# A change to a kernel

A Trainium2 kernel in Tile for eight cores. Each change is traced through the code before it is run; then its result is given, and at the end why.

## The reference

~~~python
import numpy as np
import jax
import jax.numpy as jnp
def _softmax(x, axis=-1):
    return jax.nn.softmax(x, axis=axis)
def _gelu(x):
    return jax.nn.gelu(x, approximate=True)
def _silu(x):
    return jax.nn.silu(x)
def _sigmoid(x):
    return jax.nn.sigmoid(x)
def _layernorm(x, axis=-1, eps=1e-05):
    m = jnp.mean(x, axis=axis, keepdims=True)
    v = jnp.var(x, axis=axis, keepdims=True)
    return (x - m) / jnp.sqrt(v + eps)
def _scatter_add(tgt, idx, src, axis=0):
    return tgt.at[idx].add(src)
def _segment_sum(src, seg, n):
    return jax.ops.segment_sum(src, seg, n)
kernel_name = 'mk_prb_d1_jaxref_r8_c8433b'
def setup_float32(seed: int=0):
    np.random.seed(seed)
    _w = jnp.asarray
    def _L0_attn_setup():
        import jax, jax.numpy as jnp
        import numpy as np
        import math
        B, SEQ, DIM, HEADS = (1, 256, 256, 8)
        L_INIT = 0.8 - 0.6 * math.exp(-0.3 * 1)
        EPS = 1e-06
        key = jax.random.key(0)
        ks = jax.random.split(key, 9)
        x = jax.random.normal(ks[0], (B, SEQ, DIM), jnp.float32)
        l_q1 = jax.random.normal(ks[1], (HEADS,), jnp.float32) * 0.1
        l_k1 = jax.random.normal(ks[2], (HEADS,), jnp.float32) * 0.1
        l_q2 = jax.random.normal(ks[3], (HEADS,), jnp.float32) * 0.1
        l_k2 = jax.random.normal(ks[4], (HEADS,), jnp.float32) * 0.1
        s = 1.0 / math.sqrt(DIM)
        wq = jax.random.normal(ks[5], (2 * DIM, DIM), jnp.float32) * s
        wk = jax.random.normal(ks[6], (2 * DIM, DIM), jnp.float32) * s
        wv = jax.random.normal(ks[7], (DIM, DIM), jnp.float32) * s
        wo = jax.random.normal(ks[8], (DIM, DIM), jnp.float32) * s
        return {'x': x, 'l_q1': l_q1, 'l_k1': l_k1, 'l_q2': l_q2, 'l_k2': l_k2, 'wq': wq, 'wk': wk, 'wv': wv, 'wo': wo}
    _L0_attn_in = _L0_attn_setup()
    def _L0_ffn_setup():
        import jax, jax.numpy as jnp
        import numpy as np
        TOP_K = 4
        key = jax.random.key(0)
        ks = jax.random.split(key, 8)
        B, S, D, E, H, HS = (2, 256, 256, 16, 128, 512)
        scaled = lambda k, shape, fan: jax.random.normal(k, shape, jnp.float32) * fan ** (-0.5)
        return {'x': jax.random.normal(ks[0], (B, S, D), jnp.float32), 'w_router': scaled(ks[1], (D, E), D), 'we1': scaled(ks[2], (E, D, H), D), 'we3': scaled(ks[3], (E, D, H), D), 'we2': scaled(ks[4], (E, H, D), H), 'ws1': scaled(ks[5], (D, HS), D), 'ws3': scaled(ks[6], (D, HS), D), 'ws2': scaled(ks[7], (HS, D), HS)}
    _L0_ffn_in = _L0_ffn_setup()
    _d = {'L0_attn_x': _L0_attn_in['x'], 'L0_attn_l_q1': _L0_attn_in['l_q1'], 'L0_attn_l_k1': _L0_attn_in['l_k1'], 'L0_attn_l_q2': _L0_attn_in['l_q2'], 'L0_attn_l_k2': _L0_attn_in['l_k2'], 'L0_attn_wq': _L0_attn_in['wq'], 'L0_attn_wk': _L0_attn_in['wk'], 'L0_attn_wv': _L0_attn_in['wv'], 'L0_attn_wo': _L0_attn_in['wo'], 'L0_ffn_w_router': _L0_ffn_in['w_router'], 'L0_ffn_we1': _L0_ffn_in['we1'], 'L0_ffn_we3': _L0_ffn_in['we3'], 'L0_ffn_we2': _L0_ffn_in['we2'], 'L0_ffn_ws1': _L0_ffn_in['ws1'], 'L0_ffn_ws3': _L0_ffn_in['ws3'], 'L0_ffn_ws2': _L0_ffn_in['ws2']}
    _x0 = _d['L0_attn_x']
    _d['L0_attn_x'] = jax.random.normal(jax.random.fold_in(jax.random.key(0), 1), (4, 1024, 256), dtype=_x0.dtype)
    del _x0
    return _d
def reference_float32(L0_attn_x, L0_attn_l_q1, L0_attn_l_k1, L0_attn_l_q2, L0_attn_l_k2, L0_attn_wq, L0_attn_wk, L0_attn_wv, L0_attn_wo, L0_ffn_w_router, L0_ffn_we1, L0_ffn_we3, L0_ffn_we2, L0_ffn_ws1, L0_ffn_ws3, L0_ffn_ws2):
    def _L0_attn_ref(x, l_q1, l_k1, l_q2, l_k2, wq, wk, wv, wo):
        import jax, jax.numpy as jnp
        import numpy as np
        import math
        B, SEQ, DIM, HEADS = (1, 256, 256, 8)
        L_INIT = 0.8 - 0.6 * math.exp(-0.3 * 1)
        EPS = 1e-06
        b, s, d = x.shape
        nh = HEADS
        lmbda = jnp.exp(jnp.sum(l_q1 * l_k1)) - jnp.exp(jnp.sum(l_q2 * l_k2)) + L_INIT
        q = jnp.einsum('bsd,od->bso', x, wq)
        k = jnp.einsum('bsd,od->bso', x, wk)
        v = jnp.einsum('bsd,od->bso', x, wv)
        def split_heads(t):
            return t.reshape(b, s, nh, -1).transpose(0, 2, 1, 3)
        q, k, v = map(split_heads, (q, k, v))
        def prep(t):
            dh = t.shape[-1] // 2
            t = t.reshape(b, nh, s, 2, dh)
            return t.transpose(0, 1, 3, 2, 4).reshape(b, nh * 2, s, dh)
        q, k = (prep(q), prep(k))
        dh = q.shape[-1]
        scores = jnp.einsum('bhqd,bhkd->bhqk', q, k) / math.sqrt(dh)
        causal = jnp.triu(jnp.full((s, s), -jnp.inf, dtype=scores.dtype), 1)
        attn = jax.nn.softmax((scores + causal[None, None]).astype(jnp.float32), axis=-1).astype(scores.dtype)
        attn = attn[:, :nh] - attn[:, nh:] * lmbda
        out = jnp.einsum('bhqk,bhkd->bhqd', attn, v)
        dv = out.shape[-1]
        o = out.reshape(b, nh, s, nh, dv // nh)
        o32 = o.astype(jnp.float32)
        o = (o32 * jax.lax.rsqrt(jnp.mean(o32 * o32, axis=-1, keepdims=True) + EPS)).astype(o.dtype)
        o = o.reshape(b, nh, s, dv) * (1.0 - L_INIT)
        o = o.transpose(0, 2, 1, 3).reshape(b, s, nh * dv)
        return jnp.einsum('bsd,od->bso', o, wo)
    def _L0_ffn_ref(x, w_router, we1, we3, we2, ws1, ws3, ws2):
        import jax, jax.numpy as jnp
        import numpy as np
        TOP_K = 4
        B, S, D = x.shape
        T = B * S
        E = w_router.shape[1]
        xt = x.reshape(T, D)
        probs = jax.nn.softmax(xt @ w_router, axis=-1)
        top_w, top_i = jax.lax.top_k(probs, TOP_K)
        top_w = top_w / jnp.sum(top_w, axis=-1, keepdims=True)
        cw = jnp.zeros((T, E), xt.dtype).at[jnp.arange(T)[:, None], top_i].add(top_w)
        g = jax.nn.silu(jnp.einsum('td,edh->teh', xt, we1)) * jnp.einsum('td,edh->teh', xt, we3)
        g = g * cw[:, :, None]
        moe_out = jnp.einsum('teh,ehd->td', g, we2)
        shared = jax.nn.silu(xt @ ws1) * (xt @ ws3) @ ws2
        k = TOP_K
        out = shared / (k + 1) + moe_out * (k / (k + 1))
        return out.reshape(B, S, D)
    x = L0_attn_x
    xn = _layernorm(x, axis=-1)
    x = x + _L0_attn_ref(xn, L0_attn_l_q1, L0_attn_l_k1, L0_attn_l_q2, L0_attn_l_k2, L0_attn_wq, L0_attn_wk, L0_attn_wv, L0_attn_wo) + _L0_ffn_ref(xn, L0_ffn_w_router, L0_ffn_we1, L0_ffn_we3, L0_ffn_we2, L0_ffn_ws1, L0_ffn_ws3, L0_ffn_ws2)
    return x
_drawn_inputs = setup_float32
def setup_float32(seed=0):
    import zlib
    import numpy as np
    out = dict(_drawn_inputs(seed))
    spreads = {}
    factors = {'L0_attn_l_k2': 8.0}
    for name, (base, spread) in spreads.items():
        noise = np.random.default_rng([zlib.crc32(name.encode()), seed]).standard_normal(out[name].shape)
        drawn = base * np.exp(spread * noise) if base else spread * noise
        out[name] = jnp.asarray(drawn.astype(out[name].dtype))
    for name, factor in factors.items():
        out[name] = (out[name] * factor).astype(out[name].dtype)
    return out
def setup_inputs():
    return {k: jnp.asarray(v).astype(jnp.bfloat16) for k, v in setup_float32(0).items()}
def reference(**inputs):
    out = reference_float32(**{k: v.astype(jnp.float32) for k, v in inputs.items()})
    return jax.tree.map(lambda v: v.astype(jnp.bfloat16), out)
~~~

## The kernel

This version passes the check below. Parts that the changes do not touch are left out, as marked.

~~~python
import math
import ml_dtypes
import numpy as np
import concourse.bass as bass
import concourse.tile as tile
from concourse import mybir
BF = mybir.dt.bfloat16
F32 = mybir.dt.float32
ALU = mybir.AluOpType
ACT = mybir.ActivationFunctionType
AX = mybir.AxisListType
PSUM = bass.MemoryType.PSUM
L_INIT = 0.8 - 0.6 * math.exp(-0.3 * 1)
def input_shard_spec():
    return {"L0_attn_x": (("core_a", "core_b"), None, None)}
def kernel(tc, ins, outs):
    nc = tc.nc
    out = outs[0]
    x = ins["L0_attn_x"]
    wq, wk, wv, wo = (ins["L0_attn_" + n] for n in ("wq", "wk", "wv", "wo"))
    w_r, we1, we3, we2, ws1, ws3, ws2 = (
        ins["L0_ffn_" + n] for n in ("w_router", "we1", "we3", "we2", "ws1", "ws3", "ws2")
# ... lines 23 to 27 left out
    with contextlib.ExitStack() as es:
        cst = es.enter_context(tc.tile_pool(name="cst", bufs=1))
        wrk = es.enter_context(tc.tile_pool(name="wrk", bufs=2))
        ps2 = es.enter_context(tc.tile_pool(name="ps2", bufs=2, space=PSUM))
        ps1 = es.enter_context(tc.tile_pool(name="ps1", bufs=1, space=PSUM))
        drm = es.enter_context(tc.tile_pool(name="drm", bufs=1, space=bass.MemoryType.DRAM))
        E_ = mybir.EngineType
        es.enter_context(
            tc.manual_schedule(engines={E_.PE, E_.Activation, E_.DVE, E_.Pool, E_.SP})
        )
        warm = cst.tile([128, 512], BF, name="warm")
        nc.vector.memset(warm[:], 1.0)
        x_all = cst.tile([128, 8, 256], BF, name="x_all")
        xv = x.rearrange("o (k p) d -> p (o k) d", p=128)
        ident = cst.tile([128, 128], BF, name="ident")
        w_sb = {n: cst.tile([128, k, 256], BF, name="w" + n) for n, k in (("k", 2), ("q", 2), ("v", 1))}
        w_sb["o"] = cst.tile([128, 2, 2, 128], BF, name="wo")
        x_own = cst.tile([128, 4, 256], BF, name="x_own")
        wr_sb = cst.tile([128, 2, 16], BF, name="wr_sb")
        lv = cst.tile([128, 4, 8], BF, name="lv")
        w1s = cst.tile([128, 2, 512], BF, name="w1s")
        w3s = cst.tile([128, 2, 512], BF, name="w3s")
        w1 = [cst.tile([128, 4, 2, 128], BF, name=f"w1_{g}") for g in range(4)]
        w3 = [cst.tile([128, 4, 2, 128], BF, name=f"w3_{g}") for g in range(4)]
        w2 = cst.tile([128, 20, 256], BF, name="w2")
# ... lines 53 to 60 left out
        sqd = cst.tile([128, 1], F32, name="sqd")
# ... lines 62 to 97 left out
        ones = cst.tile([128, 128], BF, name="ones")
        nc.gpsimd.memset(ones[:], 1.0)
        V = cst.tile([128, 8, 4, 33], BF, name="V")
        nc.gpsimd.memset(V[:, :, :, 32:33], 1.0)
        lp = cst.tile([128, 2, 8], F32, name="lp")
        epl = cst.tile([128, 1], F32, name="epl")
        nc.gpsimd.memset(epl[:], 1e-5)
        pw = ps1.tile([128, 512], F32, name="pw", tag="acc")
        for _ in range(7):
            nc.tensor.matmul(pw[:], lhsT=warm[:, 0:128], rhs=warm[:], start=True, stop=True)
        def tr_into(pt, srcs):
            for i, s in enumerate(srcs):
                nc.tensor.transpose(pt[:, i], s, ident[:])
        mv = cst.tile([128, 8, 2], F32, name="mv")
        rs = cst.tile([128, 8], F32, name="rs")
        nm = cst.tile([128, 8], F32, name="nm")
        nmr = cst.tile([128, 8], F32, name="nmr")
        xn = cst.tile([128, 8, 256], BF, name="xn")
        TG = ((0, 2), (2, 4), (4, 8))
        xnT = [cst.tile([128, 2, b1 - b0, 128], BF, name=f"xnT{b0}") for b0, b1 in TG]
        ve = cst.tile([128, 8], F32, name="ve")
        sd = cst.tile([128, 8], F32, name="sd")
        sts = cst.tile([128, 8, 6], F32, name="sts")
        def bn(i0, n):
            for i in range(i0, i0 + n):
                nc.vector.bn_stats(out=sts[:, i], in_=x_all[:, i])
                if i > i0:
                    nc.vector.bn_aggr(out=mv[:, i - 1], in_=sts[:, i - 1])
            nc.vector.bn_aggr(out=mv[:, i0 + n - 1], in_=sts[:, i0 + n - 1])
        def ln_a(b0, b1, root=True):
            hs = slice(b0, b1)
            nc.vector.tensor_scalar(out=ve[:, hs], in0=mv[:, hs, 1], scalar1=1e-5, scalar2=None, op0=ALU.add)
            if root:
                nc.scalar.activation(out=sd[:, hs], in_=ve[:, hs], func=ACT.Sqrt)
            nc.vector.tensor_scalar(out=nm[:, hs], in0=mv[:, hs, 0], scalar1=-1.0, scalar2=None, op0=ALU.mult)
        def ln_b(b0, b1):
            hs = slice(b0, b1)
            nc.vector.reciprocal(out=rs[:, hs], in_=sd[:, hs])
            nc.vector.tensor_tensor(out=nmr[:, hs], in0=nm[:, hs], in1=rs[:, hs], op=ALU.mult)
        sx = cst.tile([128, 4], F32, name="sx")
        ss = cst.tile([128, 4], F32, name="ss")
        jk = cst.tile([128, 256], BF, name="jk")
        def stat_sum():
            for i in range(4):
                nc.scalar.activation(out=jk[:], in_=x_all[:, 4 + i], func=ACT.Copy, accum_out=sx[:, i : i + 1])
            nc.gpsimd.tensor_scalar(out=nm[:, 4:8], in0=sx[:], scalar1=-1.0 / 256, scalar2=None, op0=ALU.mult)
        def stat_sq(i):
            nc.scalar.activation(
                out=jk[:], in_=x_all[:, 4 + i], func=ACT.Square, bias=nm[:, 4 + i : 5 + i],
                accum_out=ss[:, i : i + 1],
            )
        def xn_(i, eng):
            eng.tensor_scalar(
                out=xn[:, i], in0=x_all[:, i], scalar1=rs[:, i : i + 1], scalar2=nmr[:, i : i + 1],
                op0=ALU.mult, op1=ALU.add,
            )
        def xn_tr(t, tag):
            b0, b1 = TG[t]
            pt = ps1.tile([128, 2 * (b1 - b0), 128], BF, name="pxt", tag=tag, bufs=3 if tag == "h" else 1)
            tr_into(pt, [xn[:, i, c::2] for i in range(b0, b1) for c in range(2)])
            return lambda ev: ev(
                out=xnT[t][:].rearrange("p c k t -> p k c t"), in_=pt[:].rearrange("p (k c) t -> p k c t", c=2)
            )
# ... lines 161 to 176 left out
        wkT = cst.tile([128, 2, 2, 128], BF, name="wkT")
        wqT = cst.tile([128, 2, 2, 128], BF, name="wqT")
        wvT = cst.tile([128, 2, 128], BF, name="wvT")
        woT = cst.tile([128, 2, 2, 128], BF, name="woT")
        xn_tr(0, "h")(nc.vector.tensor_copy)
        pkt = ps2.tile([128, 2, 8, 128], BF, name="pkt", tag="S")
# ... lines 183 to 187 left out
        QT = cst.tile([128, 2, 1024], BF, name="QT")
        KT = cst.tile([128, 2, 1024], BF, name="KT")
        def proj(n, t, js, tag):
            dst, wT = (KT, wkT) if n == "k" else (QT, wqT)
            b0, b1 = TG[t]
            nt = (b1 - b0) * 128
            pk = ps1.tile([128, len(js), nt], F32, name="pk", tag=tag, bufs=3 if tag == "h" else 1)
            for j in js:
                for c in range(2):
                    nc.tensor.matmul(
                        pk[:, j - js[0]], lhsT=wT[:, c, j], rhs=xnT[t][:, c].rearrange("p k t -> p (k t)"),
                        start=(c == 0), stop=(c == 1),
                    )
            return lambda ev: ev(out=dst[:, js[0] : js[-1] + 1, b0 * 128 : b1 * 128], in_=pk[:])
        def proj_v(t, tag):
            b0, b1 = TG[t]
            pv = ps1.tile([128, b1 - b0, 128], F32, name="pv", tag=tag, bufs=3 if tag == "h" else 1)
            for i in range(b1 - b0):
                for c in range(2):
                    nc.tensor.matmul(pv[:, i], lhsT=xnT[t][:, c, i], rhs=wvT[:, c], start=(c == 0), stop=(c == 1))
            return lambda ev: ev(
                out=V[:, b0:b1, :, 0:32], in_=pv[:].rearrange("p i (h d) -> p i h d", d=32)
            )
# ... lines 211 to 216 left out
        xnO = [cst.tile([128, 2, 2, 128], BF, name=f"xnO{g}") for g in range(2)]
        def own(t):
            g, i0 = ((0, 0), (0, 1), (1, 0))[t]
            n = (1, 1, 2)[t]
            nc.vector.tensor_copy(
                out=xnO[g][:, :, i0 : i0 + n].unsqueeze(3),
                in_=xnT[t][:].rearrange("p c (i s) t -> p c i s t", s=2)[:, :, :, bass.ds(parv, 1), :],
            )
        G = [[cst.tile([128, 256], BF, name=f"G{e}_{g}") for g in range(2)] for e in range(20)]
        cwb = {(h, g): cst.tile([128, 8, 256], BF, name=f"cwb{h}_{g}") for g in range(2) for h in range(2)}
        def ffn_h(e, g, hp=None):
            if hp is None:
                hp = ps1.tile([128, 2, 256], F32, name="hp", tag="h", bufs=3)
            xo_ = xnO[g][:].rearrange("p c k t -> p c (k t)")
            for i, (w, ws) in enumerate(((w1, w1s), (w3, w3s))):
                for c in range(2):
                    lw = ws[:, c, e * 128 : e * 128 + 128] if e < 4 else w[(e - 4) // 4][:, (e - 4) % 4, c]
                    nc.tensor.matmul(hp[:, i], lhsT=lw, rhs=xo_[:, c], start=(c == 0), stop=(c == 1))
            return hp
        g0s = {}
        def ffn_act(e, g, hp, silu=False):
            th = wrk.tile([128, 256], BF, name="th", bufs=6)
            a = th if silu else wrk.tile([128, 256], BF, name="a", bufs=6)
            def s0():
                if silu:
                    nc.scalar.activation(out=th[:], in_=hp[:, 0], func=ACT.Silu)
                else:
                    nc.scalar.activation(out=th[:], in_=hp[:, 0], func=ACT.Tanh, scale=0.5)
            def s1():
                if not silu:
                    nc.vector.scalar_tensor_tensor(
                        out=a[:], in0=th[:], scalar=1.0, in1=hp[:, 0], op0=ALU.add, op1=ALU.mult
                    )
            def s2():
                if e < 4:
                    nc.vector.scalar_tensor_tensor(
                        out=G[e][g][:], in0=a[:], scalar=0.1, in1=hp[:, 1], op0=ALU.mult, op1=ALU.mult
                    )
                    return
                g0 = wrk.tile([128, 256], BF, name="g0", bufs=12)
                g0s[e, g] = g0
                if silu:
                    nc.vector.scalar_tensor_tensor(
                        out=g0[:], in0=a[:], scalar=2.0, in1=hp[:, 1], op0=ALU.mult, op1=ALU.mult
                    )
                else:
                    nc.vector.tensor_tensor(out=g0[:], in0=a[:], in1=hp[:, 1], op=ALU.mult)
            def s3():
                nc.gpsimd.tensor_tensor(
                    out=G[e][g][:], in0=g0s[e, g][:], in1=cwb[(e - 4) // 8, g][:, (e - 4) % 8],
                    op=ALU.mult,
                )
            return s0, s1, s2, s3
        cs = cst.tile([128, 16], F32, name="cs")
        lg = cst.tile([128, 4, 16], F32, name="lg")
        mx = cst.tile([128, 4, 8], F32, name="mx")
        msk = cst.tile([128, 4, 16], F32, name="msk")
        ex = cst.tile([128, 4, 16], F32, name="ex")
        den = cst.tile([128, 4], F32, name="den")
        rd = cst.tile([128, 4], F32, name="rd")
        cw = cst.tile([128, 4, 16], BF, name="cw")
        cwT = cst.tile([16, 512], BF, name="cwT")
        cwd = drm.tile([16, 512], BF, name="cwd")
        xoT = cst.tile([128, 2, 4, 128], BF, name="xoT")
        nmO = cst.tile([128, 2, 4], F32, name="nmO")
        ls = cst.tile([128, 2], F32, name="ls")
        le = cst.tile([128, 2], F32, name="le")
        nlam = cst.tile([128, 1], F32, name="nlam")
        def lam_a():
            for i in range(2):
                nc.vector.tensor_tensor(out=lp[:, i], in0=lv[:, 2 * i], in1=lv[:, 2 * i + 1], op=ALU.mult)
            nc.vector.tensor_reduce(out=ls[:], in_=lp[:], axis=AX.X, op=ALU.add)
        def lam_e():
            nc.scalar.activation(out=le[:], in_=ls[:], func=ACT.Exp)
        def lam_b():
            nc.vector.tensor_tensor(out=nlam[:], in0=le[:, 1:2], in1=le[:, 0:1], op=ALU.subtract)
            nc.vector.tensor_scalar(out=nlam[:], in0=nlam[:], scalar1=-L_INIT, scalar2=None, op0=ALU.add)
        def f_xotr():
            pto = ps1.tile([128, 8, 128], BF, name="pto", tag="h", bufs=3)
            tr_into(pto, [x_own[:, b, c::2] for c in range(2) for b in range(4)])
            return lambda: nc.vector.tensor_copy(out=xoT[:].rearrange("p c b t -> p (c b) t"), in_=pto[:])
        def f_logits():
            pl = ps1.tile([128, 5, 16], F32, name="pl", tag="h", bufs=3)
# ... lines 300 to 304 left out
            def ev():
                for t, sx in ((0, nm), (1, rs)):
                    nc.vector.tensor_copy(
                        out=nmO[:, t].unsqueeze(2),
                        in_=sx[:].rearrange("p (i s) -> p i s", s=2)[:, :, bass.ds(parv, 1)],
                    )
                nc.vector.tensor_copy(out=cs[:], in_=pl[:, 4])
                for b in range(4):
                    nc.vector.scalar_tensor_tensor(
                        out=lg[:, b], in0=cs[:], scalar=nmO[:, 0, b : b + 1], in1=pl[:, b], op0=ALU.mult, op1=ALU.add
                    )
# ... lines 316 to 337 left out
        def f_cwtr():
            pc = ps1.tile([16, 4, 128], BF, name="pc", tag="h", bufs=3)
            for b in range(4):
                nc.tensor.transpose(pc[:, b], cw[:, b], ident[:])
            def ev():
                nc.vector.tensor_copy(out=cwT[:], in_=pc[:].rearrange("e b t -> e (b t)"))
                nc.sync.dma_start(out=cwd[:], in_=cwT[:])
                for (h, g), t in cwb.items():
                    nc.sync.dma_start(
                        out=t[:],
                        in_=cwd[8 * h : 8 * h + 8, 256 * g : 256 * g + 256].unsqueeze(0).to_broadcast([128, 8, 256]),
                    )
            return ev
        def f_wotr():
            pt = ps1.tile([128, 4, 128], BF, name="ptwo", tag="h", bufs=3)
            tr_into(pt, [w_sb["o"][:, k, c] for k in range(2) for c in range(2)])
            return lambda: nc.vector.tensor_copy(out=woT[:].rearrange("p k c m -> p (k c) m"), in_=pt[:])
# ... lines 355 to 357 left out
        NR = len(rounds)
        P = {}
        SU = {}
        def s_round(r):
            U = [ps2.tile([128, 2, 512], F32, name="S", tag="S") for _ in range(2)]
            SU[r] = U
            for it, (qb, kb) in enumerate(rounds[r]):
                for c in range(2):
                    for rt in range(4):
                        nc.tensor.matmul(
                            U[rt // 2][:, rt % 2, (it * 2 + c) * 128 : (it * 2 + c + 1) * 128],
                            lhsT=KT[32 * rt : 32 * rt + 32, c, kb * 128 : kb * 128 + 128],
                            rhs=QT[32 * rt : 32 * rt + 32, c, qb * 128 : qb * 128 + 128],
                            start=True, stop=True,
                        )
        def exp_unit(r, u):
            Pt = wrk.tile([128, 2, 4, 128], BF, name=f"P{u}", bufs=5)
            P[r, u] = Pt
            nc.scalar.activation(
                out=Pt[:], in_=SU[r][u][:].rearrange("p i (c q) -> p i c q", q=128), func=ACT.Exp, scale=sc
            )
        def mask(r, u, it):
            Pt = P[r, u]
            nc.gpsimd.affine_select(
                out=Pt[:, :, 2 * it : 2 * it + 2], in_=Pt[:, :, 2 * it : 2 * it + 2],
                pattern=[[0, 2], [0, 2], [1, 128]], base=0, channel_multiplier=-1,
                compare_op=ALU.is_ge, fill=0.0,
            )
        accs = {}
        def pv_item(r, it):
            qb, kb = rounds[r][it]
            if kb == 0:
                accs[qb] = ps1.tile([128, 512], F32, name="acc", tag="acc")
            acc = accs[qb]
            for rt in range(4):
                for c in range(2):
                    s = 4 * c + rt
                    nc.tensor.matmul(
                        acc[:, 33 * s : 33 * s + 33], lhsT=P[r, rt // 2][:, rt % 2, 2 * it + c], rhs=V[:, kb, rt],
                        start=(kb == 0 and rt == 0 and c == 0), stop=(kb == qb), skip_group_check=True,
                    )
        o_all = cst.tile([128, 8, 128], F32, name="o_all")
        sq_all = cst.tile([128, 8, 128], F32, name="sq_all")
        o2_all = cst.tile([128, 8, 128], BF, name="o2_all")
        oT_own = {}
        oT_snd = {}
        rall = cst.tile([128, 8, 8], F32, name="rall")
        def post(qb):
            av = accs[qb][:, 0:264].rearrange("p (s d) -> p s d", d=33)
            r_ = rall[:, qb]
            r2 = wrk.tile([128, 4], F32, name="r2", bufs=3)
            a2 = wrk.tile([128, 2, 4, 32], F32, name="a2", bufs=3)
# ... lines 410 to 425 left out
        def rms(q0, q1):
# ... lines 427 to 429 left out
            ms = cst.tile([128, ng], F32, name=f"ms{q0}")
            y = cst.tile([128, ng], F32, name=f"y{q0}")
            yi = y[:].bitcast(mybir.dt.int32)
            t = cst.tile([128, ng], F32, name=f"t{q0}")
# ... lines 434 to 459 left out
        def otr(q0, q1):
            n = (q1 - q0) // 2
            pt = ps1.tile([128, n, 2, 128], BF, name="pto2", tag="h", bufs=3)
            tr_into(pt[:].rearrange("p n h t -> p (n h) t"), [o2_all[:, q] for q in range(q0, q1)])
            own_ = cst.tile([128, n, 128], BF, name=f"oTown{q0}")
# ... lines 465 to 469 left out
            def send():
                nc.vector.tensor_copy(
                    out=snd[:, 0 : n * 128].rearrange("p (n t) -> p n t", t=128).unsqueeze(2),
                    in_=pt[:, :, bass.ds(1 - parv, 1)],
                )
            def trig():
                cs_ = cc.sems[0 if q0 == 0 else 1]
                inc = cc.remote_dma_broadcast_einops(
                    ex_[:], snd[:], remote_sem=cs_, repeat="R p f -> S p R f",
                )
                cc.wait_inc(cs_, inc, acquire=[ex_[:]])
            def keep():
                nc.vector.tensor_copy(out=own_[:].unsqueeze(2), in_=pt[:, :, bass.ds(parv, 1)])
            return send, trig, keep
        exch = [cst.tile([128, 8, 384 if i == 0 else 129], BF, name=f"exch{i}") for i in range(2)]
        every = [cst.tile([128, 8, 256], BF, name=f"every{b}") for b in range(4)]
        snds = {0: cst.tile([128, 384], BF, name="snd0"), 6: cst.tile([128, 129], BF, name="snd6")}
        ypart = [[], []]
        ybase = [cst.tile([128, 2, 256], F32, name=f"ybase{g}") for g in range(2)]
        ycur = {}
        def f_ypart(g, e0, e1, first, last):
            def f():
                if first:
                    ycur[g] = ps1.tile([128, 2, 256], F32, name="yp", tag="h", bufs=3)
# ... lines 494 to 500 left out
                if last:
                    k = len(ypart[g])
                    sb = cst.tile([128, 2, 256], F32, name=f"yp{g}_{k}")
                    ypart[g].append(sb)
                    other = x_own[:, 2 * g : 2 * g + 2] if k == 0 else ybase[g][:]
                    def add():
                        nc.gpsimd.tensor_tensor(out=ybase[g][:], in0=sb[:], in1=other, op=ALU.add)
                    return (lambda: nc.scalar.copy(out=sb[:], in_=yp[:])), add
            return f
        ov = out.rearrange("n (i s p) d -> n p s i d", i=4, s=2)
        Yt = {}
        def y_mm(b, e0, e1, first):
            g, h = b // 2, b % 2
            if first:
                if g == 0:
                    Yt[b] = ps1.tile([128, 256], F32, name=f"Y{b}", tag="h", bufs=3)
                else:
                    if "y" not in Yt:
                        Yt["y"] = ps2.tile([128, 2, 512], F32, name="Yt", tag="S")
                    Yt[b] = Yt["y"][:, b - 2, 0:256]
            for e in range(e0, e1):
                nc.tensor.matmul(
                    Yt[b][:], lhsT=G[e][g][:, h * 128 : h * 128 + 128], rhs=w2[:, e],
                    start=(first and e == e0), stop=False, skip_group_check=True,
                )
        def wo_mm(b):
            for k in range(2):
                lh = oT_own[b] if k == 0 else oT_snd[b][:, bass.ds(peer, 1)].rearrange("p o t -> p (o t)")
                nc.tensor.matmul(
                    Yt[b][:], lhsT=lh, rhs=woT[:, k].rearrange("p c m -> p (c m)"),
                    start=False, stop=(k == 1), skip_group_check=True,
                )
        def store(b):
            g, h = b // 2, b % 2
            res = cst.tile([128, 256], BF, name=f"res{b}")
            def add():
                nc.vector.tensor_tensor(
                    out=res[:], in0=Yt[b][:], in1=ybase[0][:, h] if g == 0 else x_own[:, b], op=ALU.add
                )
            def trig():
                inc = cc.remote_dma_broadcast_einops(
                    every[b][:], res[:], remote_sem=cc.sems[4 + b], repeat="R p f -> S p R f"
                )
                cc.wait_inc(cc.sems[4 + b], inc, acquire=[every[b][:]])
                for n in range(2):
                    nc.sync.dma_start(out=ov[:, :, n, b].rearrange("n p d -> p n d"), in_=every[b][:, n::2])
            return add, trig
        ops = []
        class Op:
            def __init__(self, eng, dur, fn, deps=(), prio=5.0, take=None, free=None, ext=0.0, rel=0.0):
                self.eng, self.dur, self.fn, self.prio = eng, dur, fn, prio
                self.deps = [d for d in deps if d is not None]
                self.take, self.free, self.ext, self.rel = take, free or [], ext, rel
                self.end = None
                self.n = len(ops)
                ops.append(self)
        RING = {"h": 3, "acc": 1, "hx": 2}
        box = {}
        def put(key, f):
            def run():
                box[key] = f()
            return run
        def call(key, i, *a):
            return lambda: box[key][i](*a) if i is not None else box[key](*a)
        rS, rE, rM, rPV, rPost, rFirst = {}, {}, {}, {}, {}, {}
        def simple(key, pe, pe_dur, ev_eng, ev_dur, deps, prio):
            p = Op("PE", pe_dur, put(key, pe), deps, prio, take="h")
            e = Op(ev_eng, ev_dur, call(key, None, {"DVE": vcp, "ACT": acp}[ev_eng]), [p], 0.5, free=[p])
            return e
        xnop = [Op("Pool", 0.53, lambda i=i: xn_(i, nc.gpsimd), (), 2.0) for i in range(4, 8)]
        K1 = simple("k1", lambda: proj("k", 1, (0, 1), "h"), 0.55, "DVE", 0.6, (), 0.1)
        Q1 = simple("q1", lambda: proj("q", 1, (0, 1), "h"), 0.55, "DVE", 0.6, (), 0.2)
        V0 = simple("v0", lambda: proj_v(0, "h"), 0.3, "DVE", 0.33, (), 0.3)
        V1 = simple("v1", lambda: proj_v(1, "h"), 0.3, "DVE", 0.33, (), 0.4)
        X2 = simple("x2", lambda: xn_tr(2, "h"), 0.5, "DVE", 0.6, xnop, 1.4)
        K2 = [simple(f"k2{j}", lambda j=j: proj("k", 2, (j,), "h"), 0.53, "DVE", 0.6, [X2], 1.9) for j in range(2)]
        Q2 = [simple(f"q2{j}", lambda j=j: proj("q", 2, (j,), "h"), 0.53, "ACT", 0.48, [X2], 1.9) for j in range(2)]
        V2 = simple("v2", lambda: proj_v(2, "h"), 0.53, "ACT", 0.5, [X2], 1.95)
        own_ = [Op("DVE", 0.14, lambda: own(0), (), 1.0), Op("DVE", 0.14, lambda: own(1), (), 1.0),
                Op("DVE", 0.2, lambda: own(2), [X2], 1.3)]
        lm = Op("DVE", 0.3, lambda: lam_a(), (), 0.6)
        lm = Op("ACT", 0.1, lambda: lam_e(), [lm], 0.6)
        lm = Op("DVE", 0.25, lambda: lam_b(), [lm], 0.6)
        wo_p = Op("PE", 0.27, put("wot", f_wotr), (), 3.1, take="h", rel=11.6)
        wo_t = Op("DVE", 0.33, call("wot", None), [wo_p], 2.0, free=[wo_p])
        prevS = None
        for r in range(NR):
# ... lines 588 to 601 left out
            for it, (qb, kb) in enumerate(rounds[r]):
                dep = [rE[r, 0], rE[r, 1], V0, V1, lm] + [rM.get((r, u, it)) for u in range(2)]
                if kb >= 4:
                    dep.append(V2)
                if (r, it) != (0, 0):
                    dep.append(rPV[r, 0] if it else rPV[r - 1, 1])
                rPV[r, it] = p = Op(
                    "PE", 0.2, lambda r=r, it=it: pv_item(r, it), dep, 0.8, take="acc" if kb == 0 else None
                )
                if kb == 0:
                    first_pv = p
                if qb == kb:
                    last = p
                    ch = []
                    for k in range(6):
                        def go(qb=qb, k=k):
                            if k == 0:
                                box["post", qb] = post(qb)
                            next(box["post", qb])()
                        eng = "DVE" if k < 4 or qb == 7 else "Pool"
                        last = Op(
                            eng, (0.12, 0.13, 0.2, 0.2, 0.41, 0.41)[k] if qb < 7 else 0.2, go, [last], 0.2 if qb < 7 else 0.1,
                            free=[first_pv] if k == 3 else None,
                        )
                        if k == 0:
                            rFirst[qb] = last
                    rPost[qb] = last
        def chain_rms(q0, q1, prio):
            last = None
            n = q1 - q0
            durs = [0.06 + 0.135 * n] + [0.1 + 0.025 * n] * 9 + [0.06 + 0.135 * n]
            gen = []
            for k in range(11):
                def go(k=k):
                    if k == 0:
                        gen.extend(rms(q0, q1))
                    gen[k]()
                big = n > 2 and k == 10
                last = Op("Pool" if big else "DVE", 1.7 if big else durs[k], go, [last] if last else [rPost[q] for q in range(q0, q1)], prio)
            return last
        def chain_otr(q0, q1, rdep, prio, extra=()):
            n = q1 - q0
            key = ("otr", q0)
            p = Op("PE", 0.07 * n, put(key, lambda: otr(q0, q1)), rdep, prio, take="h")
            snd = Op("DVE", 0.09 * n / 2 + 0.05, call(key, 0), [p], 0.1)
            ex = Op("Pool", 0.25, call(key, 1), [snd, *extra], 0.0, ext=3.6 if q0 == 0 else 2.6)
            keep = Op("DVE", 0.09 * n / 2 + 0.05, call(key, 2), [p, snd], 0.1, free=[p])
            return [ex, keep]
        r05 = chain_rms(0, 6, 0.85)
        oex0 = chain_otr(0, 6, [r05], 0.7)
        r6 = chain_rms(6, 7, 0.85)
        r7 = chain_rms(7, 8, 0.1)
        LO, HI = 1e-20, 1e20
        gl = cst.tile([128, 64], F32, name="gl")
        gi = cst.tile([128, 64], F32, name="gi")
        rv = rall[:].rearrange("p a b -> p (a b)")
        gd = Op("DVE", 0.08, lambda: nc.vector.tensor_scalar(
            out=gl[:], in0=rv, scalar1=LO, scalar2=None, op0=ALU.is_ge), [rFirst[7]], 0.3)
        gd = Op("DVE", 0.08, lambda: nc.vector.scalar_tensor_tensor(
            out=gi[:], in0=rv, scalar=HI, in1=gl[:], op0=ALU.is_le, op1=ALU.mult), [gd], 0.3)
        gd = Op("DVE", 0.08, lambda: nc.vector.tensor_reduce(
            out=snds[6][:, 128:129], in_=gi[:], axis=AX.X, op=ALU.min), [gd], 0.3)
        oex1 = chain_otr(6, 8, [r6, r7], 0.1, [gd])
        xo = Op("PE", 0.5, put("xotr", f_xotr), (), 0.6, take="h")
        xo = Op("DVE", 0.6, call("xotr", None), [xo], 0.6, free=[xo])
        lgp = Op("PE", 0.25, put("lg", f_logits), [xo], 0.6, take="h")
        last = Op("DVE", 0.9, call("lg", None), [lgp], 0.6, free=[lgp])
        rops = list(router_ops())
        for f in rops:
            if isinstance(f, tuple):
                last = Op("ACT", 0.15, f[1], [last], 0.7)
            else:
                last = Op("DVE", 0.1, f, [last], 0.3)
        cwp = Op("PE", 0.27, put("cwt", f_cwtr), [last], 0.9, take="h")
        cwc = Op("DVE", 0.33, call("cwt", None), [cwp], 0.3, free=[cwp], ext=4.5)
        hc = [(e, 0) for e in range(4)] + [(e, 1) for e in range(4)]
        hc += [(e, 0) for e in range(4, 20)] + [(e, 1) for e in range(4, 20)]
        rG, seq_a = {}, []
        NSILU = 4
        lastE = [rE[NR - 1, 0], rE[NR - 1, 1]]
        tanhs, silus = [], 0
        for k, (e, g) in enumerate(hc):
            late = k >= len(hc) - NSILU
            key = ("f", e, g)
            def pe(e=e, g=g, late=late, k=k):
                hp = None
                if late and k % 2:
                    if "h" not in Yt:
                        Yt["h"] = ps2.tile([128, 2, 512], F32, name="Yh", tag="S")
                    hp = Yt["h"][:, k // 2 % 2].rearrange("p (i t) -> p i t", i=2)
                hp = ffn_h(e, g, hp)
                return ffn_act(e, g, hp, late)
            hx = late and k % 2
            h = Op("PE", 0.53, put(key, pe), ([own_[2]] if g else own_[:2]) + (lastE if hx else []), 3.0 + 0.01 * k,
                   take="hx" if hx else "h", rel=0.6 if e < 4 else 2.8 + 2.4 * ((e - 4) // 4))
            dep = [h] + ([seq_a[k - 6][0]] if k >= 6 else [])
            if late:
                t = Op("ACT", 0.27 if silus else 1.6, call(key, 0), dep + (tanhs + lastE if not silus else []), 1.1)
                silus += 1
                a_ = t
            else:
                t = Op("ACT", 0.27, call(key, 0), dep, 0.9)
                tanhs.append(t)
                a_ = Op("DVE", 0.335, call(key, 1), [t] + ([seq_a[k - 6][1]] if k >= 6 else []), 1.0)
            m = [seq_a[k - 12][2]] if k >= 20 else []
            g_ = Op("DVE", 0.335, call(key, 2), [a_] + m, 0.4, free=[h])
            if e >= 4:
                w = Op("Pool", 0.62, call(key, 3), [g_, cwc], 1.0)
            else:
                w = g_
            rG[e, g] = w
            seq_a.append((a_, g_, w))
        prev = p2 = None
        for e0, em, e1 in ((0, 4, 8), (8, 12, 15)):
            p1 = Op("PE", 1.06, f_ypart(0, e0, em, True, False), [rG[e, 0] for e in range(e0, em)] + [p2], 2.0, take="h")
            p2 = Op(
                "PE", 0.265 * (e1 - em), put(("y", e0), f_ypart(0, em, e1, False, True)),
                [p1] + [rG[e, 0] for e in range(em, e1)], 2.0,
            )
            ev = Op("ACT", 0.48, call(("y", e0), 0), [p2], 0.8, free=[p1])
            prev = Op("Pool", 1.15, call(("y", e0), 1), [ev, prev], 1.5)
        def chain_store(b, dep, prio):
            add, trig = store(b)
            a_ = Op("DVE", 0.335, add, dep, prio, free=[yh[b]] if b < 2 else None)
            return Op("Pool", 0.3, trig, [a_], 0.1)
        yh = {}
        for b in range(2):
            dep = [rG[e, 0] for e in range(15, 20)] + oex0 + [wo_t, prev]
            yh[b] = Op(
                "PE", 0.95, lambda b=b: (y_mm(b, 15, 20, True), wo_mm(b)), dep, 2.2, take="h"
            )
            chain_store(b, [yh[b]], 0.9)
        yl = {}
        for b in (2, 3):
            yl[b] = None
            for e0 in range(0, 20, 2):
                yl[b] = Op(
                    "PE", 0.27, lambda b=b, e0=e0: y_mm(b, e0, e0 + 2, e0 == 0),
                    [yl[b]] + lastE + [rG[e, 1] for e in range(e0, e0 + 2)], 4.0 + 0.2 * b,
                )
            w = Op("PE", 0.27, lambda b=b: wo_mm(b), [yl[b], wo_t] + (oex0 if b == 2 else oex1), 0.2)
            chain_store(b, [w], 0.3)
        ORDER = [
            6, 27, 3, 32, 7, 8, 28, 0, 33, 230, 9, 1, 10, 29, 231, 4, 2, 34, 11, 35,
            12, 5, 36, 232, 13, 45, 37, 233, 46, 14, 16, 15, 47, 48, 22, 234, 17, 18, 23, 235,
            49, 58, 38, 236, 39, 19, 20, 237, 40, 238, 59, 41, 239, 24, 44, 42, 240, 25, 50, 26,
            241, 257, 60, 51, 61, 52, 242, 249, 53, 43, 243, 54, 258, 244, 71, 62, 250, 259, 57, 21,
            63, 55, 251, 64, 72, 260, 253, 56, 252, 269, 65, 245, 254, 66, 246, 73, 261, 67, 255, 68,
            256, 270, 69, 76, 262, 271, 247, 70, 77, 263, 74, 75, 248, 264, 286, 78, 272, 79, 30, 281,
            31, 287, 80, 89, 288, 282, 265, 90, 283, 81, 289, 82, 284, 277, 266, 83, 91, 84, 316, 267,
            85, 268, 317, 94, 86, 278, 318, 437, 87, 95, 279, 285, 319, 280, 290, 296, 96, 291, 320, 297,
            99, 88, 292, 298, 92, 93, 100, 293, 97, 299, 98, 294, 321, 300, 101, 306, 295, 322, 112, 103,
            307, 323, 438, 113, 102, 308, 324, 309, 325, 311, 114, 104, 310, 273, 105, 439, 106, 117, 107, 274,
            341, 440, 108, 118, 275, 111, 115, 276, 116, 312, 109, 301, 119, 313, 110, 314, 302, 122, 315, 342,
            303, 120, 121, 123, 343, 336, 304, 344, 326, 305, 124, 331, 125, 327, 135, 126, 332, 328, 337, 345,
            333, 136, 127, 329, 334, 441, 330, 338, 137, 128, 335, 129, 339, 351, 130, 340, 131, 140, 352, 134,
            132, 138, 141, 353, 139, 133, 442, 354, 186, 355, 142, 371, 356, 372, 187, 443, 145, 188, 373, 143,
            357, 144, 444, 189, 146, 346, 358, 374, 190, 347, 366, 375, 359, 147, 191, 401, 360, 348, 192, 367,
            158, 149, 349, 402, 150, 368, 361, 159, 350, 403, 369, 148, 404, 362, 381, 160, 193, 370, 363, 151,
            386, 194, 405, 364, 382, 163, 195, 387, 365, 383, 376, 164, 152, 384, 196, 153, 388, 391, 377, 154,
            165, 389, 155, 396, 378, 156, 392, 379, 168, 385, 397, 393, 161, 162, 169, 398, 166, 380, 197, 394,
            399, 167, 395, 411, 170, 198, 200, 406, 199, 157, 412, 173, 400, 407, 413, 171, 172, 174, 408, 390,
            416, 414, 409, 421, 415, 175, 201, 202, 429, 176, 203, 204, 417, 464, 177, 205, 430, 465, 418, 422,
            178, 410, 431, 179, 419, 466, 432, 448, 180, 206, 181, 207, 420, 182, 423, 445, 183, 424, 223, 184,
            224, 467, 185, 225, 468, 212, 469, 446, 425, 213, 449, 447, 451, 214, 208, 450, 426, 215, 452, 209,
            216, 453, 210, 217, 454, 211, 455, 218, 427, 456, 219, 457, 428, 220, 458, 221, 433, 222, 459, 434,
            226, 470, 227, 471, 435, 228, 472, 229, 436, 460, 461, 473, 462, 463, 474, 475, 476,
        ]
        def slow(c2):
            def flat(t, dt=BF):
                return t[:].rearrange("p a b -> p (a b)").bitcast(dt) if dt != BF else t[:].rearrange("p a b -> p (a b)")
            sS, Pm = flat(cwb[0, 0], F32), flat(cwb[1, 0], F32)
            v01, v11 = flat(cwb[0, 1]), flat(cwb[1, 1])
            A, AT = v01[:, 0:1024], v01[:, 1024:2048]
            own_, snd, res = v11[:, 0:512], v11[:, 512:1024], v11[:, 1024:2048]
            ms, y, t = flat(w1s, F32)[:, 0:256], flat(w1s, F32)[:, 256:512], flat(w3s, F32)[:, 0:256]
            st_ = flat(w3s, F32)[:, 256:260]
            W = ps1.tile([128, 512], F32, name="gw", tag="h", bufs=3)
            Wb = W[:].bitcast(BF)
            for qb in range(8):
                nk = (qb + 1) * 128
                qs = slice(qb * 128, nk)
                for rt in range(4):
                    ph = slice(32 * rt, 32 * rt + 32)
                    for c in range(2):
                        for k0 in range(0, nk, 512):
                            k1 = min(nk, k0 + 512)
                            nc.tensor.matmul(
                                W[:, 0 : k1 - k0], lhsT=QT[ph, c, qs], rhs=KT[ph, c, k0:k1], start=True, stop=True
                            )
                            nc.vector.tensor_copy(out=sS[:, k0:k1], in_=W[:, 0 : k1 - k0])
                        nc.gpsimd.affine_select(
                            out=sS[:, qs], in_=sS[:, qs], pattern=[[-1, 128]], base=0, channel_multiplier=1,
                            compare_op=ALU.is_ge, fill=-3e38,
                        )
                        nc.vector.tensor_reduce(out=st_[:, 0:1], in_=sS[:, 0:nk], axis=AX.X, op=ALU.max)
                        nc.vector.tensor_scalar(
                            out=sS[:, 0:nk], in0=sS[:, 0:nk], scalar1=st_[:, 0:1], scalar2=None, op0=ALU.subtract
                        )
                        nc.scalar.activation(out=Pm[:, 0:nk], in_=sS[:, 0:nk], func=ACT.Exp, scale=sc)
                        nc.vector.tensor_reduce(out=st_[:, 1:2], in_=Pm[:, 0:nk], axis=AX.X, op=ALU.add)
                        nc.vector.reciprocal(out=st_[:, 2:3], in_=st_[:, 1:2])
                        if c == 0:
                            nc.vector.tensor_scalar(
                                out=A[:, 0:nk], in0=Pm[:, 0:nk], scalar1=st_[:, 2:3], scalar2=None, op0=ALU.mult
                            )
                        else:
                            nc.vector.tensor_tensor(out=st_[:, 3:4], in0=st_[:, 2:3], in1=nlam[:], op=ALU.mult)
                            nc.vector.scalar_tensor_tensor(
                                out=A[:, 0:nk], in0=Pm[:, 0:nk], scalar=st_[:, 3:4], in1=A[:, 0:nk],
                                op0=ALU.mult, op1=ALU.add,
                            )
                    for kb in range(qb + 1):
                        ks = slice(kb * 128, kb * 128 + 128)
                        nc.tensor.transpose(Wb[:, ks], A[:, ks], ident[:])
                    nc.vector.tensor_copy(out=AT[:, 0:nk], in_=Wb[:, 0:nk])
                    for kb in range(qb + 1):
                        nc.tensor.matmul(
                            W[:, 0:32], lhsT=AT[:, kb * 128 : kb * 128 + 128], rhs=V[:, kb, rt, 0:32],
                            start=(kb == 0), stop=(kb == qb),
                        )
                    nc.vector.tensor_copy(out=o_all[:, qb, 32 * rt : 32 * rt + 32], in_=W[:, 0:32])
                nc.vector.tensor_tensor(out=sq_all[:, qb], in0=o_all[:, qb], in1=o_all[:, qb], op=ALU.mult)
            o4 = o_all[:].rearrange("p h (g k) -> p (h g) k", k=4)
            nc.vector.tensor_reduce(
                out=ms, in_=sq_all[:].rearrange("p h (g k) -> p (h g) k", k=4), axis=AX.X, op=ALU.add
            )
            for f in newton(ms, y.bitcast(mybir.dt.int32), y, t):
                f()
            nc.vector.tensor_tensor(
                out=o2_all[:].rearrange("p h (g k) -> p (h g) k", k=4), in0=o4,
                in1=y.unsqueeze(2).to_broadcast([128, 256, 4]), op=ALU.mult,
            )
            tr_into(Wb.rearrange("p (q t) -> p q t", t=128), [o2_all[:, q] for q in range(8)])
            Wq = Wb.rearrange("p (n h t) -> p n h t", n=4, h=2)
            v4 = [v_.rearrange("p (n t) -> p n t", n=4) for v_ in (snd, own_)]
            nc.vector.tensor_copy(out=v4[0].unsqueeze(2), in_=Wq[:, :, bass.ds(1 - parv, 1)])
# ... lines 839 to 846 left out
            for b in range(4):
                g, h = b // 2, b % 2
                Yt[b] = W[:, 0:256]
                e0 = 15 if g == 0 else 0
                for e in range(e0, 20):
# ... lines 852 to 871 left out
        flag = cst.tile([1, 1], mybir.dt.int32, name="flag")
        cnt = cst.tile([1, 1], F32, name="cnt")
        with tc.collective(replica_groups=[list(range(8))], shared_outs=shared, sems=8) as cc:
            for k in ORDER:
                ops[k].fn()
            pf = ps1.tile([1, 8], F32, name="pf", tag="h", bufs=3)
# ... lines 878 to 880 left out
        bad = nc.values_load(
            flag[:], engines=(E_.PE, E_.Activation, E_.DVE, E_.Pool), min_val=0, max_val=1
        )
        with tc.If(bad > 0):
# ... lines 885 to 887 left out
~~~

## The check

Each version is built for the chip and then run in the instruction-level simulator with its race detector on. The run must end, and the outputs must be finite and agree with the reference within bounds. A version can fail by a data race, a semaphore race, a deadlock, NaN or inf, wrong values, a read of memory that it has not written, or a refusal by the build. The simulator fills memory that was never written with NaN and refuses most reads of bytes that still belong to an earlier tile. Tile gives a tile its slot at its first write; tiles of one tag take their slots in the order in which the code first writes them, while other ready work may be reordered; a deadlock over slots is found when the kernel is built. The race detector takes semaphore waits and drains, with what follows from them, as order. Queue order serves between TensorE's matmuls and transposes, except in the row-tile case below; on another engine it does not order a compute instruction's write after an earlier compute instruction's read, whatever the distance. It also counts as data races, when nothing orders them, two engines on one PSUM bank and 32-partition quadrant, reads included; two matmuls from different row tiles of one tiling mode into one bank and quadrant; and two Pool instructions in which different Q7 cores both read or both write the same 16 partitions, the cores being counted from each operand's start partition. A wait on an engine's compute instruction covers its earlier compute instructions. Most reads of SBUF or PSUM bytes last written under another tensor's name are refused, padding included.

## Change 1, to the kernel above

~~~diff
--- before.py
+++ after.py
@@ -677,7 +677,7 @@
         hc = [(e, 0) for e in range(4)] + [(e, 1) for e in range(4)]
         hc += [(e, 0) for e in range(4, 20)] + [(e, 1) for e in range(4, 20)]
         rG, seq_a = {}, []
-        NSILU = 4
+        NSILU = 10
         lastE = [rE[NR - 1, 0], rE[NR - 1, 1]]
         tanhs, silus = [], 0
         for k, (e, g) in enumerate(hc):
@@ -742,30 +742,30 @@
             w = Op("PE", 0.27, lambda b=b: wo_mm(b), [yl[b], wo_t] + (oex0 if b == 2 else oex1), 0.2)
             chain_store(b, [w], 0.3)
         ORDER = [
-            6, 27, 3, 32, 7, 8, 28, 0, 33, 230, 9, 1, 10, 29, 231, 4, 2, 34, 11, 35,
-            12, 5, 36, 232, 13, 45, 37, 233, 46, 14, 16, 15, 47, 48, 22, 234, 17, 18, 23, 235,
-            49, 58, 38, 236, 39, 19, 20, 237, 40, 238, 59, 41, 239, 24, 44, 42, 240, 25, 50, 26,
-            241, 257, 60, 51, 61, 52, 242, 249, 53, 43, 243, 54, 258, 244, 71, 62, 250, 259, 57, 21,
-            63, 55, 251, 64, 72, 260, 253, 56, 252, 269, 65, 245, 254, 66, 246, 73, 261, 67, 255, 68,
-            256, 270, 69, 76, 262, 271, 247, 70, 77, 263, 74, 75, 248, 264, 286, 78, 272, 79, 30, 281,
-            31, 287, 80, 89, 288, 282, 265, 90, 283, 81, 289, 82, 284, 277, 266, 83, 91, 84, 316, 267,
-            85, 268, 317, 94, 86, 278, 318, 437, 87, 95, 279, 285, 319, 280, 290, 296, 96, 291, 320, 297,
-            99, 88, 292, 298, 92, 93, 100, 293, 97, 299, 98, 294, 321, 300, 101, 306, 295, 322, 112, 103,
-            307, 323, 438, 113, 102, 308, 324, 309, 325, 311, 114, 104, 310, 273, 105, 439, 106, 117, 107, 274,
-            341, 440, 108, 118, 275, 111, 115, 276, 116, 312, 109, 301, 119, 313, 110, 314, 302, 122, 315, 342,
-            303, 120, 121, 123, 343, 336, 304, 344, 326, 305, 124, 331, 125, 327, 135, 126, 332, 328, 337, 345,
-            333, 136, 127, 329, 334, 441, 330, 338, 137, 128, 335, 129, 339, 351, 130, 340, 131, 140, 352, 134,
-            132, 138, 141, 353, 139, 133, 442, 354, 186, 355, 142, 371, 356, 372, 187, 443, 145, 188, 373, 143,
-            357, 144, 444, 189, 146, 346, 358, 374, 190, 347, 366, 375, 359, 147, 191, 401, 360, 348, 192, 367,
-            158, 149, 349, 402, 150, 368, 361, 159, 350, 403, 369, 148, 404, 362, 381, 160, 193, 370, 363, 151,
-            386, 194, 405, 364, 382, 163, 195, 387, 365, 383, 376, 164, 152, 384, 196, 153, 388, 391, 377, 154,
-            165, 389, 155, 396, 378, 156, 392, 379, 168, 385, 397, 393, 161, 162, 169, 398, 166, 380, 197, 394,
-            399, 167, 395, 411, 170, 198, 200, 406, 199, 157, 412, 173, 400, 407, 413, 171, 172, 174, 408, 390,
-            416, 414, 409, 421, 415, 175, 201, 202, 429, 176, 203, 204, 417, 464, 177, 205, 430, 465, 418, 422,
-            178, 410, 431, 179, 419, 466, 432, 448, 180, 206, 181, 207, 420, 182, 423, 445, 183, 424, 223, 184,
-            224, 467, 185, 225, 468, 212, 469, 446, 425, 213, 449, 447, 451, 214, 208, 450, 426, 215, 452, 209,
-            216, 453, 210, 217, 454, 211, 455, 218, 427, 456, 219, 457, 428, 220, 458, 221, 433, 222, 459, 434,
-            226, 470, 227, 471, 435, 228, 472, 229, 436, 460, 461, 473, 462, 463, 474, 475, 476,
+            32, 6, 25, 2, 33, 27, 4, 24, 0, 7, 249, 28, 34, 35, 29, 5, 8, 3, 250, 9,
+            45, 36, 251, 10, 46, 1, 252, 257, 11, 230, 258, 48, 37, 47, 281, 259, 38, 260, 282, 39,
+            58, 49, 231, 12, 59, 283, 232, 13, 60, 61, 40, 20, 26, 41, 233, 44, 42, 21, 71, 62,
+            50, 284, 16, 72, 43, 51, 234, 22, 235, 17, 73, 265, 236, 52, 237, 18, 53, 238, 266, 54,
+            76, 239, 19, 267, 55, 57, 63, 240, 77, 268, 56, 30, 14, 31, 241, 78, 79, 273, 242, 15,
+            64, 274, 65, 89, 80, 243, 23, 66, 275, 301, 90, 67, 244, 269, 68, 276, 69, 74, 245, 302,
+            291, 246, 91, 70, 303, 75, 81, 304, 82, 292, 94, 270, 83, 247, 84, 293, 95, 85, 294, 86,
+            261, 248, 96, 87, 271, 253, 88, 272, 262, 99, 254, 263, 296, 100, 255, 92, 264, 93, 256, 97,
+            297, 98, 102, 286, 101, 298, 311, 299, 287, 112, 103, 312, 288, 326, 113, 313, 104, 289, 295, 314,
+            306, 327, 105, 300, 114, 328, 277, 106, 305, 329, 278, 107, 117, 315, 108, 331, 279, 118, 109, 280,
+            111, 115, 285, 116, 307, 431, 119, 110, 308, 330, 309, 332, 122, 310, 333, 120, 121, 123, 290, 334,
+            316, 335, 336, 317, 124, 432, 125, 318, 319, 337, 320, 135, 433, 338, 321, 126, 339, 136, 435, 340,
+            322, 434, 137, 127, 323, 361, 128, 324, 129, 362, 140, 325, 130, 346, 131, 141, 363, 132, 134, 138,
+            364, 139, 133, 347, 436, 142, 365, 186, 356, 437, 348, 145, 357, 187, 143, 438, 144, 146, 349, 341,
+            188, 358, 351, 189, 147, 350, 359, 190, 148, 371, 191, 352, 158, 342, 149, 192, 353, 150, 159, 360,
+            193, 151, 354, 152, 194, 376, 355, 160, 153, 195, 154, 196, 343, 377, 155, 163, 344, 372, 161, 378,
+            162, 164, 373, 399, 379, 156, 374, 197, 165, 345, 366, 198, 157, 400, 375, 200, 168, 367, 401, 166,
+            167, 169, 199, 368, 381, 402, 201, 369, 407, 380, 202, 382, 203, 170, 423, 204, 370, 383, 205, 384,
+            424, 173, 206, 408, 385, 425, 171, 172, 174, 207, 409, 391, 426, 208, 386, 209, 410, 210, 175, 442,
+            211, 176, 387, 177, 411, 392, 388, 443, 178, 179, 389, 458, 444, 180, 403, 390, 181, 223, 412, 445,
+            182, 404, 446, 393, 447, 183, 394, 448, 224, 184, 449, 225, 185, 439, 405, 212, 406, 413, 427, 213,
+            414, 214, 440, 395, 428, 215, 441, 216, 459, 396, 217, 460, 429, 461, 218, 397, 419, 430, 219, 462,
+            220, 398, 420, 415, 221, 222, 421, 226, 416, 450, 422, 227, 463, 417, 464, 229, 465, 228, 418, 451,
+            452, 453, 454, 455, 466, 456, 467, 457, 468, 469, 470,
         ]
         def slow(c2):
             def flat(t, dt=BF):
~~~

### Trace

1. The diff has two hunks.
 - `NSILU = 4` becomes `NSILU = 10`. `late = k >= len(hc) - NSILU` then covers more of the 40 entries of `hc`. This touches the `th` and `a` tags in SBUF, the `h` tag (3 PSUM slots), the tile `Yh` of tag `S` (two banks), and the number of `Op`s created.
 - `ORDER` is replaced by a list ending at 470 instead of 476. It sets the program order in which every op function runs.

2. Op numbering, by hand. `xnop` is 0..3, the `simple` pairs run to 23, own_ 24..26, lm 27..29, wo 30 and 31. The rounds cover 36 causal pairs, two per round, so 18 rounds: 18 score ops, 36 exps, 16 masks, 36 PV ops and 48 post steps make 154, numbers 32..185 (the lines that create score, exp and mask ops are left out; the count agrees with `r05` beginning at 186). `r05` is 186..196, `oex0` 197..200, `r6` 201..211, `r7` 212..222, gd 223..225, `oex1` 226..229, xo/lg 230..233. Counting back from the end puts the first FFN op at 249. The number of router ops is taken from that.

3. New FFN numbers. k=0..7 have four ops each (249..280). k=8..29 have five each (281..390). A late k has `a_ = t` and so no s1 op: PE, ACT, DVE s2, Pool s3, at 391+4(k-30). Thus k=30 is 391..394, k=31 395..398, k=33 403..406, k=35 411..414, k=37 419..422, k=39 427..430. Y partials follow at 431..438, `yh` at 439..444, b=2 at 445..457, b=3 at 458..470. Total 471; six fewer ops than before, which matches the last entry 470.

4. Is the `h` ring of three exceeded? Walking ORDER:
 - Start: 6, 4, then 7 frees 6, 249 enters, 5 frees 4, 8 enters, 9 frees it.
 - Then 10 enters, 252 frees 249, 257 enters, 11 frees 10, 230 and 281 enter: three live (257, 230, 281), and 260 frees 257 before 12 is taken.
 - Middle: 301, 269, 291 live; 304 frees 301; 247 enters; 294 frees 291; 261 enters; 248 frees 247.
 - Late: 371, 376, 399 live; 379 and 374 free two before 197 and 366 enter. Then 381, 407, 423; 384 frees 381; 425 and 409 free the others; 391, 386, 442 enter; 443, 389 and 393 free them before 439.
 Never more than three. The free of each precedes the next fourth taker in program order, so the slots close.

5. Is the single `acc` slot taken too early? The fourth post step frees it. 41 precedes 44, 54 precedes 57, 68 precedes 74, 86 precedes 92, 108 precedes 111, 131 precedes 134, 155 precedes 161. Closed.

6. Are the two `S` slots safe? Each round's two exps precede the next score op: 33, 34 before 45; 113, 114 before 117; 169, 170 before 173. The last exps are 174 and 175. `Yh` is first written at 411, after 175, and the `Yt` tile at 458. Those are the last two users of the tag, one slot each. No slot deadlock there.

7. Does a silu placed among exps do harm? Only the first late entry in creation order (k=30) gets `tanhs + lastE`. Op 400 (k=32) indeed runs before 174. That costs table switches; a load is placed before each activation that needs one, as the Trainium skill says under ScalarE's activation LUTs, so values are unaffected.

8. `th` has six slots and a late `th` is read by s2. Near the end the sequence 387, 392, 388, 412, 389, 404, 393, 405, 413 holds at most four. `g0` has twelve slots; before cwc (248) only k=8 and two or three others are pending. Closed.

9. Now the shared PSUM tile: `hp = Yt["h"][:, k // 2 % 2].rearrange("p (i t) -> p i t", i=2)` for odd late k. Before, only k=37 (18%2=0) and k=39 (19%2=1) used it, one half each. Now:
 - k=31: 15%2=1
 - k=33: 16%2=0
 - k=35: 17%2=1
 - k=37: 18%2=0
 - k=39: 19%2=1
 Each half is one 2 KiB bank, and half 1 has three users. `RING` counts `"hx": 2` but does not name a half, and the half follows from k alone. Does ORDER finish one user of a half before the next writes it?

10. First trips: 411 (k=35, half 1), 403 (k=33, half 0), 412 silu k=35, 404 silu k=33, 405 s2 k=33, 413 s2 k=35. Then 427 (k=39 PE, half 1). Both reads of k=35, 412 and 413, come before it. Fine.

11. Next, the printed stretch: `405, 212, 406, 413, 427, 213,` then `414, 214, 440, 395, 428, 215, 441, 216, 459, 396, 217, 460, 429, 461, 218, 397`. Op 395 is the PE op of k=31, half 1. It comes after 427 and before 428, the silu of k=39, and 429, its s2. Two entries are live in `hx`, within the ring's count, but both sit in half 1. `ffn_h(e, g, hp)` for k=31 issues `start=(c == 0)` for both columns groups, so it overwrites all 512 columns that k=39 put there.

12. Can Tile's tracking rescue it? It orders by program order: 395 after 427, 428 after 395, 429 after 395. Every access is ordered, so there is no race and no stale-tile read; it is one tile with fully written bytes. The last writer wins. Op 428 takes Silu of k=31's gate and 429 multiplies by k=31's up product. `hc[31]` is (11, 1) and `hc[39]` is (19, 1). So `G[19][1]` receives the hidden values of entry 11, and Pool op 430 scales them by the routing weight of routed expert 15.

13. Size of the error. `y_mm` for b=2 and b=3 multiplies `G[19][1]` by `w2[:, 19]`. Tokens of own blocks 2 and 3 that route to expert 15 get another expert's hidden vector through expert 15's down weights. Four of sixteen experts are chosen, so about a quarter of those tokens are hit, each with a routing weight near a quarter times 4/5. That error is of order 0.1 to 0.2 on many elements, far above bf16 rounding. The printed `flag` inputs test `rall` only, so they give no sign that the slow path would rerun this.

14. The remaining half: k=37 (419) writes half 0 after 404 and 405 have read k=33. k=31's own reads, 396 and 397, follow 395 with no later writer of half 1. Only k=39 is damaged.

15. Weighing. Slots, the acc tile and score order close. The collision of 395 with 427 is fixed by the program order and occurs on every schedule. It is finite and ordered. The forecast is wrong values; the remaining doubt is only the width of the bounds.

Verdict before the run: it gives wrong values (chance of passing: 4 in 100).

### Result

The version gave wrong values.

~~~text
AssertionError: relative error 5.091168e-02 > 2e-2
assert 0.05091167663985304 < 0.02
~~~

## Trying a fix

Step 11 found this: op 395 (k=31) overwrites half 1 of `Yh` before 428 and 429 read k=39, which yields the relative error 5.091168e-02 against 2e-2. The half must follow the PE ops' order in `ORDER`, which keeps `NSILU = 10`.

~~~diff
--- before.py
+++ after.py
@@ -680,5 +680,5 @@
         NSILU = 10
         lastE = [rE[NR - 1, 0], rE[NR - 1, 1]]
-        tanhs, silus = [], 0
+        tanhs, silus, hxs = [], 0, []
         for k, (e, g) in enumerate(hc):
             late = k >= len(hc) - NSILU
@@ -689,5 +689,6 @@
                     if "h" not in Yt:
                         Yt["h"] = ps2.tile([128, 2, 512], F32, name="Yh", tag="S")
-                    hp = Yt["h"][:, k // 2 % 2].rearrange("p (i t) -> p i t", i=2)
+                    hp = Yt["h"][:, len(hxs) % 2].rearrange("p (i t) -> p i t", i=2)
+                    hxs.append(k)
                 hp = ffn_h(e, g, hp)
                 return ffn_act(e, g, hp, late)
~~~

The PE ops run as 411, 403, 427, 395, 419 and take halves 0, 1, 0, 1, 0. Op 413 precedes 427, 405 precedes 395, and 429 precedes 419, so each half is read out before it is rewritten. No tile or PSUM space is added. The remaining risk is a second ordering slip in the long `ORDER` or in left-out lines; the printed G writes precede their `y_mm` reads, so it weighs little. Chance of passing: 91 in 100.

The patched version passed the check.

The pass confirms that the reuse of the half was the only fault the check met. The patch cures it; `NSILU = 10` and the new `ORDER` stay. "The half must follow the PE ops' order" is too strong: moving 395 to 397 behind 429 in `ORDER` would also separate the users. The alternation does not track releases, so it suits this order and not any order. The patched version was not run on a chip.

## Why change 1 failed

The deciding rule is the code's own program order: every access is ordered, so no race is reported and the last writer wins. A first matmul overwrites, as the Trainium skill says of PSUM. Before the change, `NSILU = 4` let only k=37 and k=39 use the tile, on different halves. A chip running the failing order would overwrite the same bank and be wrong too (not run).

The trace in hindsight. Steps 9 to 12 decided it, and they hold. Recounted, k=31 begins at 395 and k=39 at 427, the list ends at 470, and `hc[31]` and `hc[39]` are (11, 1) and (19, 1). One step is wrong in a detail: step 8 lists 412 before 389, while `ORDER` runs 389 before 412; its bound of four still holds. Steps 2, 5 and 6 lean on the left-out lines that build `rounds` and the score, exp and mask ops. Step 13 takes what feeds `flag` partly from left-out lines, and its error size is a rough guess. The result settles the doubt left in step 15: the error exceeds the bound.

To carry over. When a change adds users to a buffer indexed by a formula such as `k // 2 % 2` and reorders the ops, list the index of each user and check in the new order that its last read precedes the next writer of that same index; a count of live users is not enough.
